# A change to a kernel

A Trainium2 kernel in raw Bass. Each change is traced through the code before it is run; then its result is given, and at the end why.

## The inputs

From the reference program:

~~~python
kernel_name = 'mk_xattn_seq_d1_seqx_r4_33b51e'
~~~

The reference program's inputs, by name, type and shape:

~~~text
x: float32 [8, 512, 512]
ctx_2048: float32 [8, 1601, 512]
L0_xattn_ln1_w: float32 [512]
L0_xattn_ln1_b: float32 [512]
L0_xattn_ln2_w: float32 [512]
L0_xattn_ln2_b: float32 [512]
L0_xattn_maa_x: float32 [512]
L0_xattn_maa_w: float32 [512]
L0_xattn_maa_k: float32 [512]
L0_xattn_maa_v: float32 [512]
L0_xattn_maa_r: float32 [512]
L0_xattn_maa_g: float32 [512]
L0_xattn_maa_w1: float32 [512, 160]
L0_xattn_maa_w2: float32 [5, 32, 512]
L0_xattn_time_decay: float32 [512]
L0_xattn_decay_w1: float32 [512, 64]
L0_xattn_decay_w2: float32 [64, 512]
L0_xattn_faaaa: float32 [32, 16, 1]
L0_xattn_Wr: float32 [512, 512]
L0_xattn_Wk: float32 [512, 512]
L0_xattn_Wv: float32 [512, 512]
L0_xattn_Wg: float32 [512, 512]
L0_xattn_Wo: float32 [512, 512]
L0_xattn_gn_w: float32 [512]
L0_xattn_gn_b: float32 [512]
L0_xattn_fmaa_k: float32 [512]
L0_xattn_fmaa_r: float32 [512]
L0_xattn_fWk: float32 [512, 512]
L0_xattn_fWr: float32 [512, 512]
L0_xattn_fWv: float32 [512, 512]
~~~

## The kernel

This version passes the check below. Parts that the changes do not touch are left out, as marked.

~~~python
from contextlib import ExitStack
import numpy as np
import concourse.bass as bass
from concourse import mybir
F32 = mybir.dt.float32
BF16 = mybir.dt.bfloat16
ALU = mybir.AluOpType
ACT = mybir.ActivationFunctionType
P = 128
BATCH, T, C = 8, 512, 512
HEAD = 16
EPS = 1e-5
G = C // P
TILES = T // P
HG = P // HEAD
J4 = 4
SLOTS = HEAD // 2
LORA = 32
DECAY = 64
KINDS = ("w", "k", "v", "r", "g")
VECS = ("ln1_w", "ln1_b", "ln2_w", "ln2_b", "maa_x", "maa_w", "maa_k", "maa_v", "maa_r", "maa_g",
        "time_decay", "faaaa", "gn_w", "gn_b", "fmaa_k", "fmaa_r")
BIG = ("Wv", "Wk", "Wr", "Wg", "Wo", "fWr", "fWk", "fWv")
SMALL = ("vecs", "lora1", "lora2", "dec1", "second", "ident", "sel_v", "sel_r", "ones",
         "avg", "center", "states", "s0")
MIX_ORDER = ("w", "v", "k", "r", "g")
MULS = len(KINDS) * G
STACK = 3 * J4 * 16
ACT_JOBS = 5 * G + 2 * G + 2 + 2 + TILES + G
DVE_JOBS = MULS + 2 * TILES
PROJECTIONS = {
    0: [(0, 1, "v")], 1: [(0, 1, "k")], 2: [(0, 1, "w")], 3: [(0, 1, "r")], 7: [(0, 0, "g"), (0, 1, "g")],
    8: [(0, 2, "v")], 9: [(0, 2, "k")], 10: [(0, 2, "w"), (0, 2, "r"), (0, 2, "g")],
    16: [(0, 3, "v")], 18: [(0, 3, "r")], 19: [(0, 3, "k")], 20: [(0, 3, "w")],
    25: [(1, 0, "v")], 26: [(1, 0, "k")], 27: [(0, 3, "g"), (1, 0, "w")], 29: [(1, 0, "r")],
}
MIX_AT = {4: "g", 22: "w", 23: "v", 24: "k", 25: "r"}
OUT_AT = {5: (0, 1), 6: (2, 3)}
RECEPTANCE_AT = {11: (0, 1), 12: (2, 3)}
KEY_AT = {13: (0, 1), 14: (2, 3)}
VALUE_AT = {15: (0, 1), 16: (2,), 17: (3,)}
TOTAL_AT = {16: (0, 1), 17: (2, 3)}
LN2_NORM, LN2_TRANSPOSE, KEY_MIX, RECEPTANCE_MIX = 7, 8, 9, 10
LN1_STATS, LN1_NORM, LN1_TRANSPOSE, LOW_RANK_IN, LOW_RANK, DECAY_AT = 16, 17, 18, 19, 21, 24
STATE_BUF = [i % 3 for i in range(SLOTS)]
STATE_AGO = [2, 2, 5] + [3] * (SLOTS - 3)
def projections(b, slot, more):
    return [(b + ahead, g, kind) for ahead, g, kind in PROJECTIONS.get(slot, ()) if more or not ahead]
class Banks:
    def __init__(self, banks, jobs_per_row):
        self.banks, self.jobs, self.n, self.loop = banks, jobs_per_row, 0, 0
        self.read = [None, None]
    def take(self, read_sem=None, value=None, per_row=None):
        at = self.n % 2
        self.n += 1
        free, self.read[at] = self.read[at], (read_sem, value, per_row)
        return self.banks[at], self.loop + self.n, free
    def enter(self, b):
        self.first, self.loop, self.kept = self.n, (b - 1) * self.jobs, list(self.read)
        if self.read[0]:
            self.read = [(sem, value + (b - 1) * per, per) if per is not None else None for sem, value, per in self.read]
    def leave(self):
        assert self.n - self.first == self.jobs and self.jobs % 2 == 0
        rows = BATCH - 2
        self.n, self.loop = self.first + rows * self.jobs, 0
        if self.kept[0] and self.kept[0][2] is not None:
            assert all(a[0] is k[0] for a, k in zip(self.read, self.kept))
            self.read = [(sem, value + rows * per, per) for sem, value, per in self.kept]
def wait(eng, sem, value):
    if isinstance(value, int) and value <= 0:
        return
    eng.wait_ge(sem, value)
def rows_done(b, ahead):
    return min(b + ahead + 1, BATCH) if isinstance(b, int) else b + ahead + 1
def build(nc, dram, out):
    with ExitStack() as ctx:
        def sb(name, shape, dt=F32):
            return ctx.enter_context(nc.sbuf_tensor(name, shape, dt))
        def psum(name):
            return ctx.enter_context(nc.psum_tensor(name, [P, T], F32))
        def sem(name):
            return ctx.enter_context(nc.semaphore(name))
        W = {n: sb(f"W_{n}", [P, G, C]) for n in BIG}
        small = {n: sb(f"c_{n}", dram[n].shape, dram[n].dtype) for n in SMALL}
        vecs = small["vecs"]
        eps, half = sb("eps", [P, 1]), sb("half", [P, 1])
        wait_carrier = sb("wait_carrier", [P, 1])
        half_gn = sb("half_gn", [P, 2, G])
        def vec(name, c):
            return vecs[:, VECS.index(name), c:c + 1]
        bufA = sb("bufA", [P, TILES, C])
        bufB = sb("bufB", [P, G, T + 1])
        bufD = sb("bufD", [P, G, T])
        x1 = sb("x1", [P, TILES, C])
        mixed = {k: sb(f"mixed_{k}", [P, G, T]) for k in "kvrg"}
        mixed["w"] = bufA
        xxx = bufA
        t4 = sb("t4", [P, T])
        tanhs = sb("tanhs", [DECAY + LORA, T])
        td, tg = tanhs[0:DECAY, :], tanhs[DECAY:DECAY + LORA, :]
        stats, mv, sd = ({n: sb(f"{name}{n}", shape) for n in (1, 2)} for name, shape in
                         (("stats", [P, TILES, 6]), ("mv", [P, TILES, 2]), ("sd", [P, TILES])))
        pk, pr, pv, pw = (sb(n, [P, 2, T]) for n in ("pk", "pr", "pv", "pw"))
        gate = sb("gate", [P, G, T])
        v_hi, v_mid, v_lo = (sb(n, [P, T], BF16) for n in ("v_hi", "v_mid", "v_lo"))
        v_stack = sb("v_stack", [3 * 32, 2, J4, T], BF16)
# ... lines 107 to 110 left out
        yg = sb("yg", [P, G, T])
        ps_bc = [psum("ps_bc0"), psum("ps_bc1")]
        ps_y, ps_f = psum("ps_y"), psum("ps_f")
        ps_a = [psum("ps_a0"), psum("ps_a1")]
        ps_d = [psum("ps_d0"), psum("ps_d1")]
        big_in = {n: sem(f"{n}_in") for n in BIG}
        small_in, x_in, res_in, out_stored = sem("small_in"), sem("x_in"), sem("res_in"), sem("out_stored")
        stack_in = [sem("stack_in0"), sem("stack_in1")]
        consts_set = sem("consts_set")
        a_full, d_full = sem("a_full"), sem("d_full")
        bc_full, kv_set, s0_set, scan_set, rs_set, red_done = map(
            sem, ("bc_full", "kv_set", "s0_set", "scan_set", "rs_set", "red_done"))
        k_set, r_set, v_set, e_set, w_set, th_set, gate_set = map(
# ... lines 124 to 131 left out
        sx_set, xxx_set, t_set, mul_set, mix_set, td_set = map(
            sem, ("sx_set", "xxx_set", "t_set", "mul_set", "mix_set", "td_set"))
# ... lines 134 to 139 left out
        def stack_loaded(b, g):
            return STACK * (2 * b + g // 2 + 1)
        block = ctx.enter_context(nc.Block())
        @block.sync
        def _(sp):
            def load_x(b):
                if isinstance(b, int) and b < 2:
                    wait(sp, td_set, 2 * b)
                else:
                    wait(sp, relu_set, G * (b - 1))
                sp.dma_start(bufA[:, :, :], x_rows[b]).then_inc(x_in, 16)
            def load_residual(b):
                wait(sp, out_stored, 16 * TILES * b)
                sp.dma_start(x1[:, :, :], x_rows[b]).then_inc(res_in, 16)
            def stack(b, g):
                s = G * b + g
                for part, (src, ready) in enumerate(((v_hi, vhi_set), (v_mid, vmid_set), (v_lo, vlo_set))):
                    wait(sp, ready, s + 1)
                    for q in range(J4):
                        sp.dma_start(v_stack[32 * part:32 * part + 32, g % 2, q, :],
                                     src[32 * q:32 * q + 32, :]).then_inc(stack_in[g % 2], 16)
            def store(b):
                for n in range(TILES):
                    wait(sp, sum_set, TILES * b + n + 1)
                    sp.dma_start(out_rows[b, :, n, :], x1[:, n, :]).then_inc(out_stored, 16)
            def row(b, prev, more):
                stack(b, 1)
                stack(b, 2)
                if more:
                    load_x(b + 1)
                stack(b, 3)
                if prev:
                    store(b - 1)
                load_residual(b)
                if more:
                    stack(b + 1, 0)
            load_x(0)
            for n in SMALL:
                sp.dma_start(small[n][:], dram[n]).then_inc(small_in, 16)
            for n in BIG:
                sp.dma_start(W[n][:, :, :], dram[n]).then_inc(big_in[n], 16)
            stack(0, 0)
            row(0, False, True)
            with sp.Fori(1, BATCH - 1) as b:
                row(b, True, True)
            row(BATCH - 1, True, False)
            store(BATCH - 1)
            sp.wait_ge(out_stored, 16 * TILES * BATCH)
        @block.tensor
        def _(pe):
            a_banks, d_banks = Banks(ps_a, ACT_JOBS), Banks(ps_d, DVE_JOBS)
            def bank_of(banks, read_sem, value, per_row):
                dst, _, free = banks.take(read_sem, value, per_row)
                if free:
                    wait(pe, free[0], free[1])
                return dst
            def product(dst, lhs, rhs):
                for c in range(G):
                    last = nc.tensor.matmul(dst, lhs(c), rhs(c), start=(c == 0), stop=(c == G - 1))
                return last
            def transposes(n, b):
                pe.wait_ge(ln_norm[n], TILES * (b + 1))
                for c in range(G):
                    dst = bank_of(a_banks, ln_out[n], G * b + c + 1, G)
                    for t in range(TILES):
                        last = nc.tensor.transpose(dst[:, P * t:P * t + P], bufA[:, t, P * c:P * c + P],
                                                   small["ident"][:])
                    last.then_inc(a_full, 1)
            def low_rank(b):
                pe.wait_ge(xxx_set, G * (b + 1))
                dst = bank_of(a_banks, t_set, 2 * b + 1, 2)
                product(dst[:, :], lambda c: small["lora1"][:, c, 0:P], lambda c: xxx[:, c, :]).then_inc(a_full, 1)
                dst = bank_of(a_banks, t_set, 2 * b + 2, 2)
                product(dst[DECAY:DECAY + LORA, :], lambda c: small["lora1"][:, c, P:P + LORA],
                        lambda c: xxx[:, c, :]).then_inc(a_full, 1)
            def mixes(b, kind, chunks):
                f = KINDS.index(kind)
                if chunks[0] == 0:
                    pe.wait_ge(t_set, 2 * (b + 1))
                for c in chunks:
                    dst = bank_of(d_banks, mul_set, MULS * b + G * MIX_ORDER.index(kind) + c + 1, MULS)
                    if kind == "g":
                        lhs, rhs = small["second"][DECAY:DECAY + LORA, P * c:P * c + P], tg
                    else:
                        lhs, rhs = small["lora2"][LORA * f:LORA * f + LORA, P * c:P * c + P], t4[LORA * f:LORA * f + LORA, :]
                    nc.tensor.matmul(dst[:, :], lhs, rhs, start=True, stop=True).then_inc(d_full, 1)
            def decay(b):
                pe.wait_ge(mix_set, MULS * b + G)
                for h in range(2):
                    dst = bank_of(a_banks, td_set, 2 * b + h + 1, 2)
                    product(dst[0:DECAY, 0:T // 2], lambda c: small["dec1"][:, c, :],
                            lambda c: bufA[:, c, T // 2 * h:T // 2 * (h + 1)]).then_inc(a_full, 1)
            def project(b, g, kind):
                s = G * b + g
                cols = slice(P * g, P * g + P)
                read_sem = {"v": vhi_set, "k": k_set, "w": e_set, "r": r_set, "g": gate_set}[kind]
                dst = bank_of(a_banks, read_sem, s + 1, G)
                if kind == "g":
                    assert gate_bank.setdefault(g, dst) is dst
                if kind == "w":
                    pe.wait_ge(td_set, 2 * (b + 1))
                    last = nc.tensor.matmul(dst[:, :], small["second"][0:DECAY, cols], td, start=True, stop=True)
                else:
                    pe.wait_ge(mix_set, MULS * b + G * (MIX_ORDER.index(kind) + 1))
                    w = W["W" + kind]
                    last = product(dst[:, :], lambda c: w[:, c, cols], lambda c: mixed[kind][:, c, :])
                last.then_inc(a_full, 1)
            def broadcast(b, g, j):
                wait(pe, kv_set, (G * b + g) * HEAD + j - 1)
                nc.tensor.matmul(ps_bc[j % 2][:, :], small["sel_v"][:, j % J4, :],
                                 v_stack[:, g % 2, j // J4, :], start=True, stop=True).then_inc(bc_full, 1)
            def reduce(b, g, i):
                s = G * b + g
                pe.wait_ge(rs_set, SLOTS * s + i + 1)
                if i == 0:
                    wait(pe, y_set, s)
                for e in range(2):
                    j = 2 * i + e
                    q = j // J4
                    last = nc.tensor.matmul(ps_y[32 * q:32 * q + 32, :], small["sel_r"][:, j % J4, :],
                                            state[:, STATE_BUF[i], e, 0:T], start=(j % J4 == 0), stop=(j % J4 == J4 - 1))
                last.then_inc(red_done, 1)
            def diagonal(s):
                pe.wait_ge(diag_set, s + 1)
                wait(pe, gsd_set, s)
                nc.tensor.matmul(ps_f[:, :], small["ones"][:], diag[:, :], start=True, stop=True).then_inc(diag_full, 1)
            def centre(s):
                pe.wait_ge(y_set, s + 1)
                nc.tensor.matmul(ps_f[:, :], small["center"][:], fin_y[:, :], start=True, stop=True).then_inc(cen_full, 1)
            def variance(s):
                pe.wait_ge(sq_set, s + 1)
                nc.tensor.matmul(ps_f[:, :], small["avg"][:], fin_s[:, :], start=True, stop=True).then_inc(var_full, 1)
            def out_proj(b, t):
                dst = bank_of(d_banks, x1_set, TILES * b + t + 1, TILES)
                pe.wait_ge(yg_set, G * (b + 1))
                product(dst[:, :], lambda c: yg[:, c, P * t:P * t + P], lambda c: W["Wo"][:, c, :]).then_inc(d_full, 1)
            def receptance(b, t):
                dst = bank_of(a_banks, rth_set, TILES * b + t + 1, TILES)
                pe.wait_ge(xr_set, G * (b + 1))
                product(dst[:, :], lambda c: bufD[:, c, P * t:P * t + P], lambda c: W["fWr"][:, c, :]).then_inc(a_full, 1)
            def key(b, f):
                dst = bank_of(a_banks, relu_set, G * b + f + 1, G)
                pe.wait_ge(xk_set, G * (b + 1))
                product(dst[:, :], lambda c: W["fWk"][:, c, P * f:P * f + P], lambda c: bufA[:, c, :]).then_inc(a_full, 1)
            def value(b, t):
                dst = bank_of(d_banks, rk_set, TILES * b + t + 1, TILES)
                pe.wait_ge(kk_set, G * (b + 1))
                product(dst[:, :], lambda c: bufD[:, c, P * t:P * t + P], lambda c: W["fWv"][:, c, :]).then_inc(d_full, 1)
            def row(b, prev, more):
                for slot in range(G * SLOTS):
                    g, i = divmod(slot, SLOTS)
                    s = G * b + g
                    finish = g > 0 or prev
                    if i == 0:
                        pe.wait_ge(stack_in[g % 2], stack_loaded(b, g))
                    broadcast(b, g, 2 * i)
                    broadcast(b, g, 2 * i + 1)
                    if finish and i == 2:
                        variance(s - 1)
                    kind = MIX_AT.get(slot)
                    mix = kind and (more or kind == "g")
                    if mix:
                        mixes(b + (kind != "g"), kind, (0, 1))
                    if prev:
                        for t in OUT_AT.get(slot, ()):
                            out_proj(b - 1, t)
                        for t in RECEPTANCE_AT.get(slot, ()):
                            receptance(b - 1, t)
                        for f in KEY_AT.get(slot, ()):
                            key(b - 1, f)
                        for t in VALUE_AT.get(slot, ()):
                            value(b - 1, t)
                    if more and slot == LOW_RANK:
                        low_rank(b + 1)
                    if more and slot == DECAY_AT:
                        decay(b + 1)
                    for at in projections(b, slot, more):
                        project(*at)
                    if finish and i == 1:
                        centre(s - 1)
                    if i == 6:
                        diagonal(s)
                    if prev and slot == LN2_TRANSPOSE:
                        transposes(2, b - 1)
                    if more and slot == LN1_TRANSPOSE:
                        transposes(1, b + 1)
                    if mix:
                        mixes(b + (kind != "g"), kind, (2, 3))
                    if i > 0:
                        reduce(b, g, i - 1)
                    elif g > 0:
                        reduce(b, g - 1, SLOTS - 1)
                    elif prev:
                        reduce(b - 1, G - 1, SLOTS - 1)
            pe.wait_ge(small_in, 16 * len(SMALL))
            transposes(1, 0)
            low_rank(0)
            mixes(0, "w", range(G))
            mixes(0, "v", range(G))
            decay(0)
            mixes(0, "k", range(G))
            pe.wait_ge(big_in["Wv"], 16)
            project(0, 0, "v")
            mixes(0, "r", range(G))
            project(0, 0, "w")
            pe.wait_ge(big_in["Wk"], 16)
            project(0, 0, "k")
            pe.wait_ge(big_in["Wr"], 16)
            project(0, 0, "r")
            pe.wait_ge(big_in["Wg"], 16)
            row(0, False, True)
            for n in ("Wo", "fWr", "fWk", "fWv"):
                pe.wait_ge(big_in[n], 16)
            with pe.Fori(1, BATCH - 1) as b:
                a_banks.enter(b)
# ... lines 355 to 373 left out
        def _(act):
            banks = Banks(ps_a, ACT_JOBS)
            def job():
                src, number, _ = banks.take()
                act.wait_ge(a_full, number)
                return src
            def norm_sd(n, b):
                act.wait_ge(ln_aggr[n], TILES * (b + 1))
                nc.scalar.activation(sd[n][:, :], mv[n][:, :, 1], ACT.Sqrt, bias=eps[:, :]).then_inc(ln_sd[n], 1)
            def norm_out(n, b):
                if n == 1:
                    wait(act, mix_set, MULS * b)
                    wait(act, sum_set, TILES * (b - 1))
                else:
                    act.wait_ge(mix_set, MULS * rows_done(b, 1))
                for c in range(G):
                    src = job()
                    nc.scalar.activation(bufB[:, c, 1:T + 1], src[:, :], ACT.Identity, bias=vec(f"ln{n}_b", c),
                                         scale=vec(f"ln{n}_w", c)).then_inc(ln_out[n], 1)
            def low_rank(b):
                wait(act, mul_set, MULS * b)
                nc.scalar.activation(t4[:, :], job()[:, :], ACT.Tanh).then_inc(t_set, 1)
                nc.scalar.activation(tg, job()[DECAY:DECAY + LORA, :], ACT.Tanh).then_inc(t_set, 1)
            def decay(b):
                wait(act, e_set, G * b)
                for h in range(2):
                    nc.scalar.activation(tanhs[0:DECAY, T // 2 * h:T // 2 * (h + 1)], job()[0:DECAY, 0:T // 2],
                                         ACT.Tanh).then_inc(td_set, 1)
            def project(b, g, kind):
                s, par = G * b + g, g % 2
                src = job()
                if kind == "v":
                    wait(act, dv_set, s - 1)
                    nc.scalar.activation(pv[:, par, :], src[:, :], ACT.Copy).then_inc(v_set, 1)
                    wait(act, bc_full, HEAD * (s - 1))
                    if isinstance(s, int) and s == 0:
                        pass
                    elif g > 0:
                        act.wait_ge(stack_in[(g - 1) % 2], stack_loaded(b, g - 1))
                    else:
                        act.wait_ge(stack_in[1], stack_loaded(b - 1, G - 1))
                    nc.scalar.activation(v_hi[:, :], src[:, :], ACT.Copy).then_inc(vhi_set, 1)
                elif kind == "k":
                    wait(act, kv_set, HEAD * (s - 1))
                    wait(act, diag_set, s - 1)
                    nc.scalar.activation(pk[:, par, :], src[:, :], ACT.Copy).then_inc(k_set, 1)
                elif kind == "r":
                    wait(act, rs_set, SLOTS * (s - 1))
                    wait(act, diag_set, s - 1)
                    act.wait_ge(vlo_set, s + 1)
                    nc.scalar.activation(pr[:, par, :], src[:, :], ACT.Copy).then_inc(r_set, 1)
                elif kind == "w":
                    wait(act, scan_set, HEAD * (s - 1))
                    nc.scalar.activation(pw[:, par, :], src[:, :], ACT.Exp, bias=vec("time_decay", g)).then_inc(e_set, 1)
                    act.wait_ge(e_set, s + 1)
                    nc.scalar.activation(pw[:, par, :], pw[:, par, :], ACT.Exp, scale=-1.0).then_inc(w_set, 1)
                else:
                    wait(act, yg_set, s + 1 - G)
                    nc.scalar.activation(gate[:, g, :], src[:, :], ACT.Tanh, scale=0.5).then_inc(th_set, 1)
            def v_middle(s, g):
                act.wait_ge(vrest_set, s + 1)
                nc.scalar.activation(v_mid[:, :], pr[:, g % 2, :], ACT.Copy).then_inc(vmid_set, 1)
            def centred(s):
                act.wait_ge(cen_full, s + 1)
                nc.scalar.activation(fin_y[:, :], ps_f[:, :], ACT.Copy).then_inc(yc_set, 1)
                wait(act, yn_set, s)
                nc.scalar.activation(fin_s[:, :], ps_f[:, :], ACT.Square).then_inc(sq_set, 1)
            def group_sd(s):
                act.wait_ge(var_full, s + 1)
                nc.scalar.activation(fin_s[:, :], ps_f[:, :], ACT.Sqrt, bias=eps[:, :]).then_inc(gsd_set, 1)
            def group_affine(s, g):
                act.wait_ge(yn_set, s + 1)
                nc.scalar.activation(fin_y[:, :], fin_y[:, :], ACT.Identity, bias=half_gn[:, 1, g:g + 1],
                                     scale=half_gn[:, 0, g:g + 1]).then_inc(z_set, 1)
            def receptance(b, t):
                nc.scalar.activation(bufB[:, t, 0:T], job()[:, :], ACT.Tanh, scale=0.5).then_inc(rth_set, 1)
                act.wait_ge(rth_set, TILES * b + t + 1)
                nc.scalar.activation(bufB[:, t, 0:T], bufB[:, t, 0:T], ACT.Identity, bias=half[:, :],
                                     scale=0.5).then_inc(rr_set, 1)
            def key(b, f):
                if f == 0:
                    act.wait_ge(rth_set, TILES * (b + 1))
                nc.scalar.activation(bufD[:, f, :], job()[:, :], ACT.Relu).then_inc(relu_set, 1)
                act.wait_ge(relu_set, G * b + f + 1)
                nc.scalar.activation(bufD[:, f, :], bufD[:, f, :], ACT.Square).then_inc(kk_set, 1)
            def row(b, prev, more):
                for slot in range(G * SLOTS):
                    g, i = divmod(slot, SLOTS)
                    s = G * b + g
                    finish = g > 0 or prev
                    if finish and i == 4:
                        group_affine(s - 1, (g - 1) % G)
                    if finish and i == 2:
                        group_sd(s - 1)
                    if prev:
                        if slot == LN2_NORM - 1:
                            norm_sd(2, b - 1)
                        for t in RECEPTANCE_AT.get(slot, ()):
                            receptance(b - 1, t)
                        for f in KEY_AT.get(slot, ()):
                            key(b - 1, f)
                    if more and slot == LN1_NORM - 1:
                        norm_sd(1, b + 1)
                    if more and slot == LOW_RANK:
                        low_rank(b + 1)
                    if more and slot == DECAY_AT:
                        decay(b + 1)
                    for row_, group, kind in projections(b, slot - 1, more):
                        if kind == "v":
                            v_middle(G * row_ + group, group)
                    for at in projections(b, slot, more):
                        project(*at)
                    if finish and i == 1:
                        centred(s - 1)
                    if prev and slot == LN2_TRANSPOSE:
                        norm_out(2, b - 1)
                    if more and slot == LN1_TRANSPOSE:
                        norm_out(1, b + 1)
            act.wait_ge(small_in, 16 * len(SMALL))
            act.wait_ge(consts_set, 3)
            norm_sd(1, 0)
# ... lines 495 to 518 left out
        def _(dve):
            banks = Banks(ps_d, DVE_JOBS)
            def job():
                src, number, _ = banks.take()
                dve.wait_ge(d_full, number)
                return src
            def pair(b, g, i):
                s, par, two = G * b + g, g % 2, state[:, STATE_BUF[i]]
                if i == 0:
                    dve.wait_ge(k_set, s + 1)
                wait(dve, red_done, SLOTS * s + i + 1 - STATE_AGO[i])
                nc.vector.tensor_copy(two[:, :, 0], small["s0"][:, b, g, 2 * i:2 * i + 2]).then_inc(s0_set, 1)
                for e in range(2):
                    dve.wait_ge(bc_full, HEAD * s + 2 * i + e + 1)
                    nc.vector.tensor_tensor(two[:, e, 1:T + 1], ps_bc[e][:, :], pk[:, par, :], ALU.mult)\
                        .then_inc(kv_set, 1)
                if i == 0:
                    dve.wait_ge(w_set, s + 1)
                dve.wait_ge(s0_set, SLOTS * s + i + 1)
                for e in range(2):
                    dve.wait_ge(kv_set, HEAD * s + 2 * i + e + 1)
                    nc.vector.tensor_tensor_scan(two[:, e, 1:T + 1], pw[:, par, :], two[:, e, 1:T + 1],
                                                 two[:, e, 0:1], ALU.mult, ALU.add).then_inc(scan_set, 1)
            def diagonal(b, g):
                s, par = G * b + g, g % 2
                dve.wait_ge(r_set, s + 1)
                wait(dve, y_set, s)
                nc.vector.scalar_tensor_tensor(diag[:, :], pr[:, par, :], vec("faaaa", g), pk[:, par, :],
                                               ALU.mult, ALU.mult).then_inc(diag_set, 1)
            def diagonal_v(b, g):
                s = G * b + g
                dve.wait_ge(diag_full, s + 1)
                dve.wait_ge(v_set, s + 1)
                nc.vector.tensor_tensor(diag[:, :], ps_f[:, :], pv[:, g % 2, :], ALU.mult).then_inc(dv_set, 1)
            def sum_y(s):
                dve.wait_ge(red_done, SLOTS * (s + 1))
                dve.wait_ge(dv_set, s + 1)
                wait(dve, yg_set, s)
                nc.vector.tensor_tensor(fin_y[:, :], ps_y[:, :], diag[:, :], ALU.add).then_inc(y_set, 1)
            def group_rs(s):
                dve.wait_ge(gsd_set, s + 1)
                nc.vector.reciprocal(fin_s[:, :], fin_s[:, :]).then_inc(grs_set, 1)
            def gate_silu(b, g):
                dve.wait_ge(th_set, G * b + g + 1)
                nc.vector.scalar_tensor_tensor(gate[:, g, :], gate[:, g, :], 1.0,
                                               gate_bank[g][:, :], ALU.add, ALU.mult).then_inc(gate_set, 1)
            def norm_stats(n, src, b, t):
                nc.vector.bn_stats(stats[n][:, t, :], src[:, t, :]).then_inc(ln_stats[n], 1)
            def norm_aggr(n, b):
                dve.wait_ge(ln_stats[n], TILES * (b + 1))
                nc.vector.memset(wait_carrier[:, :], 0.0)
                for t in range(TILES):
                    nc.vector.bn_aggr(mv[n][:, t, :], stats[n][:, t, :]).then_inc(ln_aggr[n], 1)
            def norm(n, src, b):
                dve.wait_ge(ln_sd[n], b + 1)
                nc.vector.reciprocal(sd[n][:, :], sd[n][:, :]).then_inc(ln_rs[n], 1)
                dve.wait_ge(ln_rs[n], b + 1)
                if n == 2:
                    dve.wait_ge(td_set, 2 * rows_done(b, 1))
                for t in range(TILES):
                    nc.vector.tensor_scalar(bufA[:, t, :], src[:, t, :], mv[n][:, t, 0:1], sd[n][:, t:t + 1],
# ... lines 580 to 591 left out
            def low_rank_in(b):
                dve.wait_ge(ln_out[1], G * (b + 1))
                for c in range(G):
                    dve.wait_ge(sx_set, G * b + c + 1)
                    nc.vector.scalar_tensor_tensor(xxx[:, c, :], bufD[:, c, :], vec("maa_x", c), bufB[:, c, 1:T + 1],
                                                   ALU.mult, ALU.add).then_inc(xxx_set, 1)
            def mixes(b, kind):
                if kind == "w":
                    dve.wait_ge(t_set, 2 * (b + 1))
                else:
                    wait(dve, {"v": vhi_set, "k": k_set, "r": r_set, "g": gate_set}[kind], G * b)
                for c in range(G):
                    src = job()
                    nc.vector.scalar_tensor_tensor(mixed[kind][:, c, :], src[:, :], vec(f"maa_{kind}", c), bufD[:, c, :],
                                                   ALU.add, ALU.mult).then_inc(mul_set, 1)
            def residual(b, t):
                if t == 0:
                    dve.wait_ge(res_in, 16 * (b + 1))
                src = job()
                nc.vector.tensor_tensor(x1[:, t, :], src[:, :], x1[:, t, :], ALU.add).then_inc(x1_set, 1)
                dve.wait_ge(x1_set, TILES * b + t + 1)
                norm_stats(2, x1, b, t)
# ... lines 614 to 619 left out
            def key_mix(b):
                dve.wait_ge(ln_out[2], G * (b + 1))
                channel_mix(b, "fmaa_k", bufA, xk_set)
            def receptance_mix(b):
                dve.wait_ge(xk_set, G * (b + 1))
                channel_mix(b, "fmaa_r", bufD, xr_set)
            def value(b, t):
                dve.wait_ge(rr_set, TILES * b + t + 1)
                src = job()
                nc.vector.tensor_tensor(bufB[:, t, 0:T], src[:, :], bufB[:, t, 0:T], ALU.mult).then_inc(rk_set, 1)
            def row(b, prev, more):
                for slot in range(G * SLOTS):
                    g, i = divmod(slot, SLOTS)
                    s = G * b + g
                    finish = g > 0 or prev
                    if finish and i == 1:
                        sum_y(s - 1)
                    pair(b, g, i)
                    if finish and i == 2:
                        group_rs(s - 1)
                    if i == 5:
                        diagonal(b, g)
                    if i == 7:
                        diagonal_v(b, g)
                    for row_, group, kind in projections(b, slot, more):
                        if kind == "g":
                            gate_silu(row_, group)
                    kind = MIX_AT.get(slot)
                    if kind and (more or kind == "g"):
                        mixes(b + (kind != "g"), kind)
                    if prev:
                        for t in OUT_AT.get(slot, ()):
                            residual(b - 1, t)
                        if slot == LN2_NORM - 1:
                            norm_aggr(2, b - 1)
                        if slot == LN2_NORM:
                            norm(2, x1, b - 1)
                        if slot == KEY_MIX:
                            shift(2, b - 1, sxc_set)
                            key_mix(b - 1)
                        if slot == RECEPTANCE_MIX:
                            receptance_mix(b - 1)
                        for t in VALUE_AT.get(slot, ()):
                            value(b - 1, t)
                    if more and slot == LN1_STATS:
                        dve.wait_ge(x_in, 16 * (b + 2))
                        for t in range(TILES):
                            norm_stats(1, bufA, b + 1, t)
                        norm_aggr(1, b + 1)
                    if more and slot == LN1_NORM:
                        norm(1, bufA, b + 1)
                    if more and slot == LOW_RANK_IN:
                        shift(1, b + 1, sx_set)
                        low_rank_in(b + 1)
# ... lines 674 to 706 left out
        def _(pool):
            def read_out(b, g, i):
                s = G * b + g
                if i == 0:
                    pool.wait_ge(r_set, s + 1)
                pool.wait_ge(scan_set, HEAD * s + 2 * i + 2)
                nc.gpsimd.tensor_tensor(state[:, STATE_BUF[i], :, 0:T], state[:, STATE_BUF[i], :, 0:T],
                                        pr[:, g % 2, :].unsqueeze(1).to_broadcast([P, 2, T]), ALU.mult)\
                    .then_inc(rs_set, 1)
            def v_less_first(s, g):
                wait(pool, rs_set, SLOTS * (s - 1))
                wait(pool, diag_set, s - 1)
                pool.wait_ge(vhi_set, s + 1)
                nc.gpsimd.tensor_tensor(pr[:, g % 2, :], pv[:, g % 2, :], v_hi[:, :], ALU.subtract).then_inc(vrest_set, 1)
            def v_third(s, g):
                pool.wait_ge(vmid_set, s + 1)
                nc.gpsimd.tensor_tensor(v_lo[:, :], pr[:, g % 2, :], v_mid[:, :], ALU.subtract).then_inc(vlo_set, 1)
            def normalise_y(s):
                pool.wait_ge(grs_set, s + 1)
                nc.gpsimd.tensor_tensor(fin_y[:, :], fin_y[:, :], fin_s[:, :], ALU.mult).then_inc(yn_set, 1)
            def gated_y(b, g):
                s = G * b + g
                pool.wait_ge(z_set, s + 1)
                pool.wait_ge(gate_set, s + 1)
                if g == 0:
                    wait(pool, x1_set, TILES * b)
                nc.gpsimd.tensor_tensor(yg[:, g, :], fin_y[:, :], gate[:, g, :], ALU.mult).then_inc(yg_set, 1)
            def edge(n, b):
# ... lines 735 to 737 left out
                else:
                    pool.wait_ge(mix_set, MULS * rows_done(b, 1))
                nc.gpsimd.tensor_copy(bufB[:, :, 0], small["states"][:, b, n - 1, :]).then_inc(ln_edge[n], 1)
            def mixes(b, kind):
                for c in range(G):
                    pool.wait_ge(mul_set, MULS * b + G * MIX_ORDER.index(kind) + c + 1)
                    nc.gpsimd.tensor_tensor(mixed[kind][:, c, :], mixed[kind][:, c, :], bufB[:, c, 1:T + 1], ALU.add)\
                        .then_inc(mix_set, 1)
            def total(b, t):
                pool.wait_ge(rk_set, TILES * b + t + 1)
                nc.gpsimd.tensor_tensor(x1[:, t, :], x1[:, t, :], bufB[:, t, 0:T], ALU.add).then_inc(sum_set, 1)
            def row(b, prev, more):
                for slot in range(G * SLOTS):
                    g, i = divmod(slot, SLOTS)
                    s = G * b + g
                    finish = g > 0 or prev
                    read_out(b, g, i)
                    if finish and i == 3:
                        normalise_y(s - 1)
                    if finish and i == 4:
                        gated_y(*((b, g - 1) if g > 0 else (b - 1, G - 1)))
                    for row_, group, kind in projections(b, slot - 1, more):
                        if kind == "v":
                            v_third(G * row_ + group, group)
                    for row_, group, kind in projections(b, slot, more):
                        if kind == "v":
                            v_less_first(G * row_ + group, group)
                    kind = MIX_AT.get(slot)
                    if kind and (more or kind == "g"):
                        mixes(b + (kind != "g"), kind)
                    if prev and slot == LN2_TRANSPOSE:
                        edge(2, b - 1)
                    if prev:
                        for t in TOTAL_AT.get(slot, ()):
                            total(b - 1, t)
                    if more and slot == LN1_TRANSPOSE:
                        edge(1, b + 1)
            pool.wait_ge(small_in, 16 * len(SMALL))
            edge(1, 0)
            for kind in MIX_ORDER[:-1]:
# ... lines 778 to 790 left out
def kernel(**inputs):
# ... lines 792 to 796 left out
    def chunks(w):
        return np.ascontiguousarray(w.reshape(-1, P, w.shape[1]).transpose(1, 0, 2))
    def channel_major(v):
        v = v.reshape(v.shape[:-1] + (G, P))
        return np.moveaxis(v, -1, 0)
    vectors = dict(a, faaaa=a["faaaa"].reshape(C), gn_w=a["gn_w"][jh], gn_b=a["gn_b"][jh])
    ctx_rows = a["ctx_2048"]
    eye, row, col = np.eye(P, dtype=np.float32), np.arange(P)[:, None], np.arange(P)[None, :]
    same_head = (row % HG == col % HG).astype(np.float32)
    arrays = {
        "x": a["x"],
        "vecs": np.stack([channel_major(vectors[n]) for n in VECS], axis=1),
        "lora1": chunks(a["maa_w1"]),
        "lora2": a["maa_w2"][:4].reshape(4 * LORA, C),
        "dec1": chunks(a["decay_w1"]),
        "second": np.concatenate([a["decay_w2"], a["maa_w2"][4]]),
        "ident": eye,
        "sel_v": np.stack([((np.arange(96)[:, None] % 32) == HG * jj + col // HEAD) for jj in range(J4)], axis=1)
        .astype(ml_dtypes.bfloat16),
        "sel_r": np.stack([(np.arange(32)[None, :] == HG * jj + row // HEAD) for jj in range(J4)], axis=1)
        .astype(np.float32),
        "ones": (row // HEAD == col % HG).astype(np.float32),
# ... lines 819 to 828 left out
    dram = {n: nc.dram_tensor(f"in_{n}", v.shape, mybir.dt.from_np(v.dtype), kind="ExternalInput").ap()
            for n, v in arrays.items()}
    out = nc.dram_tensor("out_0", (BATCH, T, C), F32, kind="ExternalOutput").ap()
# ... lines 832 to 835 left out
~~~

## The check

Each version is built for the chip and then run in the instruction-level simulator with its race detector on. The run must end, and the outputs must be finite and agree with the reference within bounds. A version can fail by a data race, a semaphore race, a deadlock, NaN or inf, wrong values, a read of memory that it has not written, or a refusal by the build. The simulator fills memory that was never written with NaN and refuses most reads of bytes that still belong to an earlier tile.

## Change 1, to the kernel above

~~~diff
--- before.py
+++ after.py
@@ -21,8 +21,8 @@
 VECS = ("ln1_w", "ln1_b", "ln2_w", "ln2_b", "maa_x", "maa_w", "maa_k", "maa_v", "maa_r", "maa_g",
         "time_decay", "faaaa", "gn_w", "gn_b", "fmaa_k", "fmaa_r")
 BIG = ("Wv", "Wk", "Wr", "Wg", "Wo", "fWr", "fWk", "fWv")
-SMALL = ("vecs", "lora1", "lora2", "dec1", "second", "ident", "sel_v", "sel_r", "ones",
-         "avg", "center", "states", "s0")
+SMALL = ("vecs", "lora1", "lora2", "lora2g", "dec1", "dec2", "ident", "sel_v", "sel_r", "ones",
+         "avg", "center", "states")
 MIX_ORDER = ("w", "v", "k", "r", "g")
 MULS = len(KINDS) * G
 STACK = 3 * J4 * 16
@@ -41,7 +41,10 @@
 VALUE_AT = {15: (0, 1), 16: (2,), 17: (3,)}
 TOTAL_AT = {16: (0, 1), 17: (2, 3)}
 LN2_NORM, LN2_TRANSPOSE, KEY_MIX, RECEPTANCE_MIX = 7, 8, 9, 10
-LN1_STATS, LN1_NORM, LN1_TRANSPOSE, LOW_RANK_IN, LOW_RANK, DECAY_AT = 16, 17, 18, 19, 21, 24
+LN1_STATS, LN1_NORM, LN1_TRANSPOSE, LOW_RANK_IN, LOW_RANK, DECAY_SLOT = 16, 17, 18, 19, 21, 24
+FINISH = {"centre": 1, "variance": 2, "rs": 2, "normalise": 3, "affine": 4, "gated": 4,
+          "diagonal": 5, "head_sums": 6, "diagonal_v": 7}
+REDUCE_FIRST = ()
 STATE_BUF = [i % 3 for i in range(SLOTS)]
 STATE_AGO = [2, 2, 5] + [3] * (SLOTS - 3)
 def projections(b, slot, more):
@@ -96,8 +99,9 @@
         mixed["w"] = bufA
         xxx = bufA
         t4 = sb("t4", [P, T])
-        tanhs = sb("tanhs", [DECAY + LORA, T])
-        td, tg = tanhs[0:DECAY, :], tanhs[DECAY:DECAY + LORA, :]
+        tg = sb("tg", [P, P])
+        td = sb("td", [P, T // 2])
+        s0 = sb("s0", [P, G, HEAD])
         stats, mv, sd = ({n: sb(f"{name}{n}", shape) for n in (1, 2)} for name, shape in
                          (("stats", [P, TILES, 6]), ("mv", [P, TILES, 2]), ("sd", [P, TILES])))
         pk, pr, pv, pw = (sb(n, [P, 2, T]) for n in ("pk", "pr", "pv", "pw"))
@@ -114,7 +118,7 @@
         ps_a = [psum("ps_a0"), psum("ps_a1")]
         ps_d = [psum("ps_d0"), psum("ps_d1")]
         big_in = {n: sem(f"{n}_in") for n in BIG}
-        small_in, x_in, res_in, out_stored = sem("small_in"), sem("x_in"), sem("res_in"), sem("out_stored")
+        small_in, x_in, res_in, s0_in, out_stored = map(sem, ("small_in", "x_in", "res_in", "s0_in", "out_stored"))
         stack_in = [sem("stack_in0"), sem("stack_in1")]
         consts_set = sem("consts_set")
         a_full, d_full = sem("a_full"), sem("d_full")
@@ -148,6 +152,9 @@
                 else:
                     wait(sp, relu_set, G * (b - 1))
                 sp.dma_start(bufA[:, :, :], x_rows[b]).then_inc(x_in, 16)
+            def load_s0(b, g):
+                wait(sp, s0_set, SLOTS * (G * b + g + 1 - G))
+                sp.dma_start(s0[:, g, :], dram["s0"][:, b, g, :]).then_inc(s0_in, 16)
             def load_residual(b):
                 wait(sp, out_stored, 16 * TILES * b)
                 sp.dma_start(x1[:, :, :], x_rows[b]).then_inc(res_in, 16)
@@ -163,19 +170,26 @@
                     wait(sp, sum_set, TILES * b + n + 1)
                     sp.dma_start(out_rows[b, :, n, :], x1[:, n, :]).then_inc(out_stored, 16)
             def row(b, prev, more):
+                load_s0(b, G - 1)
                 stack(b, 1)
+                if more:
+                    load_s0(b + 1, 0)
                 stack(b, 2)
                 if more:
                     load_x(b + 1)
+                    load_s0(b + 1, 1)
                 stack(b, 3)
                 if prev:
                     store(b - 1)
                 load_residual(b)
                 if more:
+                    load_s0(b + 1, 2)
                     stack(b + 1, 0)
             load_x(0)
             for n in SMALL:
                 sp.dma_start(small[n][:], dram[n]).then_inc(small_in, 16)
+            for g in range(G - 1):
+                load_s0(0, g)
             for n in BIG:
                 sp.dma_start(W[n][:, :, :], dram[n]).then_inc(big_in[n], 16)
             stack(0, 0)
@@ -210,8 +224,11 @@
                 dst = bank_of(a_banks, t_set, 2 * b + 1, 2)
                 product(dst[:, :], lambda c: small["lora1"][:, c, 0:P], lambda c: xxx[:, c, :]).then_inc(a_full, 1)
                 dst = bank_of(a_banks, t_set, 2 * b + 2, 2)
-                product(dst[DECAY:DECAY + LORA, :], lambda c: small["lora1"][:, c, P:P + LORA],
-                        lambda c: xxx[:, c, :]).then_inc(a_full, 1)
+                for c in range(G):
+                    for n in range(TILES):
+                        last = nc.tensor.matmul(dst[LORA * n:LORA * n + LORA, 0:P], small["lora1"][:, c, P:P + LORA],
+                                                xxx[:, c, P * n:P * n + P], start=(c == 0), stop=(c == G - 1))
+                last.then_inc(a_full, 1)
             def mixes(b, kind, chunks):
                 f = KINDS.index(kind)
                 if chunks[0] == 0:
@@ -219,16 +236,24 @@
                 for c in chunks:
                     dst = bank_of(d_banks, mul_set, MULS * b + G * MIX_ORDER.index(kind) + c + 1, MULS)
                     if kind == "g":
-                        lhs, rhs = small["second"][DECAY:DECAY + LORA, P * c:P * c + P], tg
+                        for n in range(TILES):
+                            rows = slice(LORA * n, LORA * n + LORA)
+                            last = nc.tensor.matmul(dst[:, P * n:P * n + P], small["lora2g"][rows, P * c:P * c + P],
+                                                    tg[rows, :], start=True, stop=True)
                     else:
-                        lhs, rhs = small["lora2"][LORA * f:LORA * f + LORA, P * c:P * c + P], t4[LORA * f:LORA * f + LORA, :]
-                    nc.tensor.matmul(dst[:, :], lhs, rhs, start=True, stop=True).then_inc(d_full, 1)
+                        rows = slice(LORA * f, LORA * f + LORA)
+                        last = nc.tensor.matmul(dst[:, :], small["lora2"][rows, P * c:P * c + P], t4[rows, :],
+                                                start=True, stop=True)
+                    last.then_inc(d_full, 1)
             def decay(b):
                 pe.wait_ge(mix_set, MULS * b + G)
-                for h in range(2):
-                    dst = bank_of(a_banks, td_set, 2 * b + h + 1, 2)
-                    product(dst[0:DECAY, 0:T // 2], lambda c: small["dec1"][:, c, :],
-                            lambda c: bufA[:, c, T // 2 * h:T // 2 * (h + 1)]).then_inc(a_full, 1)
+                dst = [bank_of(a_banks, td_set, 2 * b + h + 1, 2) for h in range(2)]
+                for c in range(G):
+                    for h in range(2):
+                        last = nc.tensor.matmul(dst[h][DECAY * h:DECAY * h + DECAY, 0:T // 2], small["dec1"][:, c, :],
+                                                mixed["w"][:, c, T // 2 * h:T // 2 * (h + 1)], start=(c == 0), stop=(c == G - 1))
+                        if c == G - 1:
+                            last.then_inc(a_full, 1)
             def project(b, g, kind):
                 s = G * b + g
                 cols = slice(P * g, P * g + P)
@@ -238,7 +263,10 @@
                     assert gate_bank.setdefault(g, dst) is dst
                 if kind == "w":
                     pe.wait_ge(td_set, 2 * (b + 1))
-                    last = nc.tensor.matmul(dst[:, :], small["second"][0:DECAY, cols], td, start=True, stop=True)
+                    for h in range(2):
+                        rows = slice(DECAY * h, DECAY * h + DECAY)
+                        last = nc.tensor.matmul(dst[:, T // 2 * h:T // 2 * (h + 1)], small["dec2"][rows, cols], td[rows, :],
+                                                start=True, stop=True)
                 else:
                     pe.wait_ge(mix_set, MULS * b + G * (MIX_ORDER.index(kind) + 1))
                     w = W["W" + kind]
@@ -259,6 +287,13 @@
                     last = nc.tensor.matmul(ps_y[32 * q:32 * q + 32, :], small["sel_r"][:, j % J4, :],
                                             state[:, STATE_BUF[i], e, 0:T], start=(j % J4 == 0), stop=(j % J4 == J4 - 1))
                 last.then_inc(red_done, 1)
+            def reduce_last(b, g, i, prev):
+                if i > 0:
+                    reduce(b, g, i - 1)
+                elif g > 0:
+                    reduce(b, g - 1, SLOTS - 1)
+                elif prev:
+                    reduce(b - 1, G - 1, SLOTS - 1)
             def diagonal(s):
                 pe.wait_ge(diag_set, s + 1)
                 wait(pe, gsd_set, s)
@@ -294,7 +329,9 @@
                         pe.wait_ge(stack_in[g % 2], stack_loaded(b, g))
                     broadcast(b, g, 2 * i)
                     broadcast(b, g, 2 * i + 1)
-                    if finish and i == 2:
+                    if slot in REDUCE_FIRST:
+                        reduce_last(b, g, i, prev)
+                    if finish and i == FINISH["variance"]:
                         variance(s - 1)
                     kind = MIX_AT.get(slot)
                     mix = kind and (more or kind == "g")
@@ -311,13 +348,13 @@
                             value(b - 1, t)
                     if more and slot == LOW_RANK:
                         low_rank(b + 1)
-                    if more and slot == DECAY_AT:
+                    if more and slot == DECAY_SLOT:
                         decay(b + 1)
                     for at in projections(b, slot, more):
                         project(*at)
-                    if finish and i == 1:
+                    if finish and i == FINISH["centre"]:
                         centre(s - 1)
-                    if i == 6:
+                    if i == FINISH["head_sums"]:
                         diagonal(s)
                     if prev and slot == LN2_TRANSPOSE:
                         transposes(2, b - 1)
@@ -325,12 +362,8 @@
                         transposes(1, b + 1)
                     if mix:
                         mixes(b + (kind != "g"), kind, (2, 3))
-                    if i > 0:
-                        reduce(b, g, i - 1)
-                    elif g > 0:
-                        reduce(b, g - 1, SLOTS - 1)
-                    elif prev:
-                        reduce(b - 1, G - 1, SLOTS - 1)
+                    if slot not in REDUCE_FIRST:
+                        reduce_last(b, g, i, prev)
             pe.wait_ge(small_in, 16 * len(SMALL))
             transposes(1, 0)
             low_rank(0)
@@ -393,12 +426,12 @@
             def low_rank(b):
                 wait(act, mul_set, MULS * b)
                 nc.scalar.activation(t4[:, :], job()[:, :], ACT.Tanh).then_inc(t_set, 1)
-                nc.scalar.activation(tg, job()[DECAY:DECAY + LORA, :], ACT.Tanh).then_inc(t_set, 1)
+                nc.scalar.activation(tg[:, :], job()[:, 0:P], ACT.Tanh).then_inc(t_set, 1)
             def decay(b):
                 wait(act, e_set, G * b)
                 for h in range(2):
-                    nc.scalar.activation(tanhs[0:DECAY, T // 2 * h:T // 2 * (h + 1)], job()[0:DECAY, 0:T // 2],
-                                         ACT.Tanh).then_inc(td_set, 1)
+                    rows = slice(DECAY * h, DECAY * h + DECAY)
+                    nc.scalar.activation(td[rows, :], job()[rows, 0:T // 2], ACT.Tanh).then_inc(td_set, 1)
             def project(b, g, kind):
                 s, par = G * b + g, g % 2
                 src = job()
@@ -461,9 +494,9 @@
                     g, i = divmod(slot, SLOTS)
                     s = G * b + g
                     finish = g > 0 or prev
-                    if finish and i == 4:
+                    if finish and i == FINISH["affine"]:
                         group_affine(s - 1, (g - 1) % G)
-                    if finish and i == 2:
+                    if finish and i == FINISH["variance"]:
                         group_sd(s - 1)
                     if prev:
                         if slot == LN2_NORM - 1:
@@ -476,14 +509,14 @@
                         norm_sd(1, b + 1)
                     if more and slot == LOW_RANK:
                         low_rank(b + 1)
-                    if more and slot == DECAY_AT:
+                    if more and slot == DECAY_SLOT:
                         decay(b + 1)
                     for row_, group, kind in projections(b, slot - 1, more):
                         if kind == "v":
                             v_middle(G * row_ + group, group)
                     for at in projections(b, slot, more):
                         project(*at)
-                    if finish and i == 1:
+                    if finish and i == FINISH["centre"]:
                         centred(s - 1)
                     if prev and slot == LN2_TRANSPOSE:
                         norm_out(2, b - 1)
@@ -525,9 +558,10 @@
             def pair(b, g, i):
                 s, par, two = G * b + g, g % 2, state[:, STATE_BUF[i]]
                 if i == 0:
+                    dve.wait_ge(s0_in, 16 * (s + 1))
                     dve.wait_ge(k_set, s + 1)
                 wait(dve, red_done, SLOTS * s + i + 1 - STATE_AGO[i])
-                nc.vector.tensor_copy(two[:, :, 0], small["s0"][:, b, g, 2 * i:2 * i + 2]).then_inc(s0_set, 1)
+                nc.vector.tensor_copy(two[:, :, 0], s0[:, g, 2 * i:2 * i + 2]).then_inc(s0_set, 1)
                 for e in range(2):
                     dve.wait_ge(bc_full, HEAD * s + 2 * i + e + 1)
                     nc.vector.tensor_tensor(two[:, e, 1:T + 1], ps_bc[e][:, :], pk[:, par, :], ALU.mult)\
@@ -635,11 +669,11 @@
                     if finish and i == 1:
                         sum_y(s - 1)
                     pair(b, g, i)
-                    if finish and i == 2:
+                    if finish and i == FINISH["rs"]:
                         group_rs(s - 1)
-                    if i == 5:
+                    if i == FINISH["diagonal"]:
                         diagonal(b, g)
-                    if i == 7:
+                    if i == FINISH["diagonal_v"]:
                         diagonal_v(b, g)
                     for row_, group, kind in projections(b, slot, more):
                         if kind == "g":
@@ -752,9 +786,9 @@
                     s = G * b + g
                     finish = g > 0 or prev
                     read_out(b, g, i)
-                    if finish and i == 3:
+                    if finish and i == FINISH["normalise"]:
                         normalise_y(s - 1)
-                    if finish and i == 4:
+                    if finish and i == FINISH["gated"]:
                         gated_y(*((b, g - 1) if g > 0 else (b - 1, G - 1)))
                     for row_, group, kind in projections(b, slot - 1, more):
                         if kind == "v":
@@ -809,7 +843,8 @@
         "lora1": chunks(a["maa_w1"]),
         "lora2": a["maa_w2"][:4].reshape(4 * LORA, C),
         "dec1": chunks(a["decay_w1"]),
-        "second": np.concatenate([a["decay_w2"], a["maa_w2"][4]]),
+        "lora2g": np.tile(a["maa_w2"][4], (TILES, 1)),
+        "dec2": np.tile(a["decay_w2"], (2, 1)),
         "ident": eye,
         "sel_v": np.stack([((np.arange(96)[:, None] % 32) == HG * jj + col // HEAD) for jj in range(J4)], axis=1)
         .astype(ml_dtypes.bfloat16),
~~~

### Trace

1. Hunks in order.
   - `SMALL` drops `second` and `s0` and gains `lora2g` and `dec2`.
   - `DECAY_AT` becomes `DECAY_SLOT`; `FINISH` and an empty `REDUCE_FIRST` appear.
   - `tanhs` is replaced by `tg` [128,128], `td` [128,256] and `s0` [128,4,16].
   - A single semaphore `s0_in` is added.
   - SP gains `load_s0`, with calls in `row` and in the prologue.
   - PE `low_rank` writes four 32-partition slices of one `ps_a` bank.
   - PE `mixes` for "g" issues four K=32 matmuls into one `ps_d` bank.
   - PE `decay` interleaves two `ps_a` banks at partitions 0 and 64.
   - PE `project` for "w" issues two K=64 matmuls into one bank.
   - `reduce_last` is factored out, and slot numbers are read from `FINISH`.
   - ACT `low_rank` and `decay` write the new shapes.
   - DVE `pair` waits on `s0_in` and copies from `s0`.
   - Host arrays `lora2g` and `dec2` are tiled.

2. Names and counts. `SMALL` had 13 entries and has 13 again, so `16 * len(SMALL)` is 208 on both sides. `FINISH` gives centre 1, variance 2, rs 2, normalise 3, affine 4, gated 4, diagonal 5, head_sums 6 and diagonal_v 7, the same numbers as the literals it replaces. With `REDUCE_FIRST = ()`, the first call never runs and the last always does, so the reduce order is unchanged. `dram` is built from all of `arrays`; the array line for `s0` lies in lines left out, and the old `small["s0"][:, b, g, 2 * i:2 * i + 2]` fixes its shape as [128, 8, 4, 16].

3. Space per partition. Freed: `tanhs` 2048, `second` 2048, resident `s0` 8·4·16·4 = 2048. Added: `tg` 512, `td` 1024, `s0` 256, `lora2g` 2048, `dec2` 2048. The net change is 256 bytes fewer.

4. PE `low_rank`. For each c, n runs 0..3 and writes `dst[32n:32n+32, 0:128]` with start at c=0. Does a start for n=1 erase group n=0? The Trainium skill's PSUM page limits a first matmul's clearing to the bank and the quadrants written. Each n is its own quadrant, so the sums survive. After c=3 all 128 partitions are written, so `job()[:, 0:P]` reads only written bytes. Row 32n+l, column p holds time 128n+p. `last` carries one `a_full` increment, as before. Matmuls complete in program order, so the increment covers all sixteen.

5. PE `mixes` "g". Weights `lora2g[32n:32n+32, ...]` and moving `tg[32n:32n+32, :]` start on the same partition, and the output is columns 128n..128n+127. These are consistent with step 4 and the tiling of `a["maa_w2"][4]`. Each start clears bits but not data, and no n accumulates, so the values stand. Reuse of `tg` is guarded by `wait(act, mul_set, MULS * b)`, reached after the previous row's g multiplications.

6. A hazard remains in step 5. Row tiles 0, 32, 64 and 96 write the same bank and the same quadrants back to back, with no wait between them. The skill's PSUM page says different row tiles may not access one bank at once, and that such writes collide. `project` "w" does likewise with rows 0..63 and 64..127. This is a possible bank conflict; whether the check models two writes of one engine this way cannot be read from the code. It stays open as a second candidate.

7. `decay`. Both banks are taken first, so the waits of both precede the matmuls. Increments of `a_full` come at c=3, h=0, then at c=3, h=1, matching job numbers n+1 and n+2. The groups are in different banks, so interleaving is harmless. ACT reads rows 0..63 of the first bank and 64..127 of the second, and writes the same partitions of `td`. `project` "w" waits `td_set` 2(b+1), then pairs `dec2[64h:64h+64]` with `td[64h:64h+64]` into columns 256h onward. The values match. Overwriting `td` is guarded by `e_set` G·b.

8. `load_s0` overwrite and order of issue. The load for (b, g) waits `s0_set` 8·(4b+g−3). For (1,0) that is 8: all eight copies of group (0,0). For (0,3) it is 0, so no wait. For (7,3) it is 224, the copies through group (6,3). DVE completes the old reads before the new write, so `s0` itself has no overwrite hazard. Issue order is (0,0), (0,1), (0,2), (0,3), (1,0) and so on, matching s.

9. Deadlock along SP? In row b, the load of (b,3) needs group (b−1,3), which finishes at the end of the previous row, and precedes `stack(b, 1)`, needed only at slot 8. The load of (b+1,0) needs slot 7 and precedes `stack(b, 2)`, needed at slot 16. The load of (b+1,1) needs slot 15 and precedes `stack(b, 3)`, needed at slot 24. The load of (b+1,2) needs slot 23 and precedes `stack(b+1, 0)`, whose v is projected at slot 25. No cycle appears.

10. The read side of `s0_in`. DVE waits `dve.wait_ge(s0_in, 16 * (s + 1))`, hence 16, 32, 48, 64 for the first groups. The prologue runs `for g in range(G - 1): load_s0(0, g)` with wait values 8·(g−3) = −24, −16 and −8, all dropped by `value <= 0`. Three DMAs therefore go out together, each adding 16 to the one `s0_in`. Can 16 be reached without (0,0) having landed?

11. The skill's DMA page says each DMA's increments come from up to 16 engines finishing independently, that completion is not FIFO per issuing engine, and that two DMAs in flight on one semaphore can let an earlier wait pass early. So, unless another wait orders them, increments from (0,1) or (0,2) could fill the 16 that DVE takes as (0,0). Does another wait order them? SP issues all three before `stack(0, 0)` and waits on none. Nothing printed waits on `s0_in` between them.

12. Middle trip, b=3: the loads of (3,1) and (3,2) are issued at slots 16 and 24 of row 2, and (3,0) at slot 8. DVE waits for (3,0), 16·13 = 208, only at the start of row 3, so increments of (3,1) and (3,2) may already be counted. The same overlap holds each row. For contrast, `big_in` has one semaphore per weight, `small_in` is awaited only at its total, and `stack_in` is split in two with ACT waiting for the earlier stack before overwriting `v_hi`. `s0_in` has no such device.

13. Weighing. Steps 10 to 12 likely give a wait that different increments can meet, from the first group on. If it passes early, the copy may also read unlanded `s0` bytes, but the semaphore ambiguity would be the root. The row-tile overlap of step 6 is second, depending on how same-engine bank writes are judged. The rest closes. The forecast is a semaphore race on `s0_in`.

Verdict before the run: it fails with a semaphore race (chance of passing: 13 in 100).

### Result

The version failed with a data race.

~~~text
PsumBankConflict: PSUM bank conflict (core 0): PE WRITE(ps_a1) and the earlier PE WRITE(ps_a1) both use PSUM bank 5, partitions 0-31, and nothing orders them: the earlier instruction is PE instruction #65 and engine PE is only synchronized with PE instructions through #62. PSUM collision: two Tensor Engine matmuls from different row tiles (stationary operands at SBUF partitions 0 and 64, tiling mode 64x128) write the same PSUM bank quadrant (partitions 0-127 and 0-127) without ordering. The PE array runs different row tiles of one tiling mode concurrently; on trn2 this is NRT error 1004 (PSUM_COLLISION) at 4 or more fp32 columns per matmul and silently wrong sums at 1-2 columns.
Prior Instruction I-496 :  PE Matmult wait:S[td_set]>=2 out=[dt.float32@ps_a1_set:[[512, 128], [1, 256]]] in=[dt.float32@td_set:[[256, 64], [1, 256]], dt.float32@c_dec2_set:[[512, 64], [1, 128]]] start_tensor_calc=True stop_tensor_calc=True tile_size=(64, 128) tile_position=(0, 0) 
Current Instruction I-497 :  PE Matmult out=[dt.float32@ps_a1_set+256:[[512, 128], [1, 256]]] in=[dt.float32@td_set+16384:[[256, 64], [1, 256]], dt.float32@c_dec2_set+32768:[[512, 64], [1, 128]]] start_tensor_calc=True stop_tensor_calc=True tile_size=(64, 128) tile_position=(64, 0)  update:S[a_full]++1
~~~

## Trying a fix

Step 6 found it, in `project` "w": I-496 and I-497, row tiles 0 and 64, both write ps_a1, bank 5, unordered. A completion wait can separate the row tiles that share a bank; `mixes` "g" then takes three per chunk. The `s0_in` hazard suspected in steps 10 to 12 also gets one semaphore per group.

~~~diff
--- before.py
+++ after.py
@@ -119,5 +119,7 @@
         ps_d = [psum("ps_d0"), psum("ps_d1")]
         big_in = {n: sem(f"{n}_in") for n in BIG}
-        small_in, x_in, res_in, s0_in, out_stored = map(sem, ("small_in", "x_in", "res_in", "s0_in", "out_stored"))
+        small_in, x_in, res_in, out_stored = map(sem, ("small_in", "x_in", "res_in", "out_stored"))
+        s0_in = [sem(f"s0_in{g}") for g in range(G)]
+        w_part, g_part = sem("w_part"), sem("g_part")
         stack_in = [sem("stack_in0"), sem("stack_in1")]
         consts_set = sem("consts_set")
@@ -155,5 +157,5 @@
             def load_s0(b, g):
                 wait(sp, s0_set, SLOTS * (G * b + g + 1 - G))
-                sp.dma_start(s0[:, g, :], dram["s0"][:, b, g, :]).then_inc(s0_in, 16)
+                sp.dma_start(s0[:, g, :], dram["s0"][:, b, g, :]).then_inc(s0_in[g], 16)
             def load_residual(b):
                 wait(sp, out_stored, 16 * TILES * b)
@@ -241,4 +243,7 @@
                             last = nc.tensor.matmul(dst[:, P * n:P * n + P], small["lora2g"][rows, P * c:P * c + P],
                                                     tg[rows, :], start=True, stop=True)
+                            if n < TILES - 1:
+                                last.then_inc(g_part, 1)
+                                pe.wait_ge(g_part, (G * b + c) * (TILES - 1) + n + 1)
                     else:
                         rows = slice(LORA * f, LORA * f + LORA)
@@ -268,4 +273,7 @@
                         last = nc.tensor.matmul(dst[:, T // 2 * h:T // 2 * (h + 1)], small["dec2"][rows, cols], td[rows, :],
                                                 start=True, stop=True)
+                        if h == 0:
+                            last.then_inc(w_part, 1)
+                            pe.wait_ge(w_part, s + 1)
                 else:
                     pe.wait_ge(mix_set, MULS * b + G * (MIX_ORDER.index(kind) + 1))
@@ -559,5 +567,5 @@
                 s, par, two = G * b + g, g % 2, state[:, STATE_BUF[i]]
                 if i == 0:
-                    dve.wait_ge(s0_in, 16 * (s + 1))
+                    dve.wait_ge(s0_in[g], 16 * (b + 1))
                     dve.wait_ge(k_set, s + 1)
                 wait(dve, red_done, SLOTS * s + i + 1 - STATE_AGO[i])
~~~

Each row tile now starts after the previous one's completion increment. `w_part` counts one per group in ascending s, `g_part` three per chunk, so the waits are met by PE's own earlier matmuls. Each `s0_in[g]` has one load outstanding: its next load waits for the copies that follow DVE's wait. The risk is a wrong count across the loop, or a fault hidden behind the first; the printed call order supports the counts. Chance of passing: 87 in 100.

The patched version passed the check.

The run confirms that ordering the row tiles removes the bank conflict; the patched version was not run on a chip. It cures the fault: `w_part` and `g_part` order exactly the writes that share a bank. Given up is the overlap of the row tiles in a chunk or projection, while the packed `td` and `tg` stay. The `g_part` waits and the split of `s0_in` were not tested alone. The counts across the loop also rest on the calls in PE's loop body and last row, which lie in lines left out. One semaphore per group is not the only precaution for `s0_in`: a wait by SP for each load before it issues the next would order the increments too.

## Why change 1 failed

The deciding rule is in the message and the Trainium skill's PSUM page: different row tiles must not write one bank × quadrant at once. That page measured error 1004 from four fp32 columns per matmul, and these matmuls write 256 and 128, so a chip can meet the fault too. Disjoint columns do not help.

Before the change, `project` for "w" and each chunk of `mixes` "g" filled a bank with one matmul, from one row tile, and the waits in `bank_of` stood between fills.

The trace in hindsight. Step 6 found the lines and the rule, then left it: "whether the check models two writes of one engine this way cannot be read from the code". The check runs with a race detector and lists a data race as a failure, and the cited page says the hardware raises an error for such unordered writes. The pair follows from the code on every schedule, so step 13 ranked it too low. Step 5's "the values stand" also ignored the collision.

Steps 10 to 13 made `s0_in` the forecast, at 13 in 100 to pass. The version did fail, but with another fault: the reported failure says nothing of `s0_in`, and the patched version splits that semaphore. The space sum (6144 freed, 5888 added) and the column-tile argument of step 4 hold.

To carry over. When several matmuls write one PSUM bank, check the partitions of each stationary operand: different row tiles of one tiling mode that write the same bank quadrant need ordering between them, even with disjoint columns.
